# A change to a kernel

A Trainium2 kernel in raw Bass. Each change is traced through the code before it is run; then its result is given, and at the end why.

## The inputs

From the reference program:

~~~python
kernel_name = 'mk_xattn_ffn_d2_seqx_r4_33d37f'
~~~

The reference program's inputs, by name, type and shape:

~~~text
x: float32 [8, 256, 256]
ctx_1024: float32 [8, 256, 256]
L0_xattn_ln1_w: float32 [256]
L0_xattn_ln1_b: float32 [256]
L0_xattn_ln2_w: float32 [256]
L0_xattn_ln2_b: float32 [256]
L0_xattn_Wq: float32 [256, 1024]
L0_xattn_Wkv: float32 [256, 2048]
L0_xattn_Wo: float32 [1024, 256]
L0_ffn_w_router: float32 [16, 256]
L0_ffn_gate_up_proj: float32 [16, 256, 1024]
L0_ffn_down_proj: float32 [16, 512, 256]
L0_ffn_w_gate: float32 [512, 256]
L0_ffn_w_up: float32 [512, 256]
L0_ffn_w_down: float32 [256, 512]
L1_xattn_Wq: float32 [256, 256]
L1_xattn_bq: float32 [256]
L1_xattn_Wk: float32 [256, 256]
L1_xattn_bk: float32 [256]
L1_xattn_Wv: float32 [256, 256]
L1_xattn_bv: float32 [256]
L1_xattn_Wo: float32 [256, 256]
L1_xattn_bo: float32 [256]
L1_ffn_gate_w: float32 [8, 256]
L1_ffn_w_gate: float32 [8, 1024, 256]
L1_ffn_w_up: float32 [8, 1024, 256]
L1_ffn_w_down: float32 [8, 256, 1024]
~~~

## The kernel

This version passes the check below. Parts that the changes do not touch are left out, as marked.

~~~python
import math
from contextlib import ExitStack
import concourse.bass as bass
from concourse import mybir
F32 = mybir.dt.float32
F32R = mybir.dt.float32r
BF16 = mybir.dt.bfloat16
I32 = mybir.dt.int32
U32 = mybir.dt.uint32
ALU = mybir.AluOpType
ACT = mybir.ActivationFunctionType
AX = mybir.AxisListType
P = 128
EPS = 1e-5
# ... lines 15 to 18 left out
        self.eng, self.sem, self.n = eng, sem, 0
# ... lines 20 to 26 left out
def wait(eng, sem, value):
    if not isinstance(value, int) or value > 0:
        eng.wait_ge(sem, value)
# ... lines 30 to 42 left out
def attend_latents(nc, g, io):
    NB, S, D, KC = g.NB, g.S, g.D, g.KC
    N = 2 * S
    NC = N // P
    DH = 64
    PAIRS, GROUPS = 8, 4
    INNER = PAIRS * P
    QSCALE = 1.0 / DH ** 0.5
    with ExitStack() as ctx:
        def sb(name, shape, dt=F32):
            return ctx.enter_context(nc.sbuf_tensor(name, shape, dt))
        def psum(name, shape):
            return ctx.enter_context(nc.psum_tensor(name, shape, F32))
        def sem(name):
            return ctx.enter_context(nc.semaphore(name))
        ctx_in, lat, xn = sb("a_ctx_in", [P, 2, D]), sb("a_lat", [P, 2, D]), sb("a_xn", [P, 4, D])
        stats, mv, rstd = sb("a_stats", [P, 6, 6]), sb("a_mv", [P, 6, 2]), sb("a_rstd", [P, 6])
        var, tmp, guess = sb("a_var", [P, 4]), sb("a_tmp", [P, 4]), sb("a_guess", [P, 4], I32)
        affine, zeros = sb("a_affine", [P, 4, KC]), sb("a_zeros", [P, D])
        full = sb("a_full", [P, KC, N])
# ... lines 63 to 69 stand in the diff
        q_hh = [sb(f"a_q_hh{i}", [P, 2, S], F32R) for i in range(2)]
        q_l = [sb(f"a_q_l{i}", [P, 2, S], F32R) for i in range(2)]
        halves = [slice(0, DH), slice(DH, P)]
# ... lines 73 to 78 stand in the diff
        o_h, o_l = sb("a_o_h", [P, PAIRS, S], F32R), sb("a_o_l", [P, PAIRS, S], F32R)
        scores = [psum(f"a_s{i}", [P, N]) for i in range(2)]
        turned_p = [psum(f"a_t{i}", [P, NC, P]) for i in range(2)]
        out_p, k_p, v_p = psum("a_out_p", [P, 2, S]), psum("a_k_p", [P, N]), psum("a_v_p", [P, 2, 2 * P])
        q_p = psum("a_q_p", [P, N])
        loaded, const_in, zeroed, stored = sem("a_loaded"), sem("a_const_in"), sem("a_zeroed"), sem("a_stored")
        w_in = [sem(f"a_w_in{i}") for i in range(2)]
        wh_set, w_ready, ident_set, chain = sem("a_wh_set"), sem("a_w_ready"), sem("a_ident_set"), sem("a_chain")
        normed, inputs_turned, filled = sem("a_normed"), sem("a_inputs_turned"), sem("a_filled")
# ... lines 88 to 94 left out
        y_done, added = sem("a_y_done"), sem("a_added")
# ... lines 96 to 105 left out
        with nc.Block() as block:
            @block.sync
            def _(sp):
# ... lines 109 to 128 left out
                for i, name in enumerate(("L0_xattn_ln1_w", "L0_xattn_ln1_b", "L0_xattn_ln2_w", "L0_xattn_ln2_b")):
                    sp.dma_start(affine[:, i, :], io[name]).then_inc(const_in, 16)
# ... lines 131 to 133 left out
                for i in range(2, PIECES + OUT_PIECES):
                    load_piece(i)
# ... lines 136 to 144 stand in the diff
                    pool.wait_ge(kvh_set, KC * b + kc + 1)
                    pool.tensor_tensor(kvT_l[bp][:, kc, :], full[:, kc, :], kvT_h[bp][:, kc, :],
                                       ALU.subtract).then_inc(kvl_set, 1)
                def low_o(b, r):
                    pool.wait_ge(oh_set, PAIRS * b + r + 1)
                    pool.tensor_tensor(o_l[:, r, :], o_full[r % 4][:, :], o_h[:, r, :], ALU.subtract).then_inc(ol_set, 1)
# ... lines 151 to 163 left out
                def step(b, bp, first, last):
                    for r in range(PAIRS):
                        if r in (5, 6) and last < 2:
                            low_kv(b + 1, 1 - bp, r - 5)
                        if r >= 2:
                            low_o(b, r - 2)
                        elif not first:
                            low_o(b - 1, PAIRS + r - 2)
# ... lines 172 to 226 left out
                def turn(b, r, j):
                    s = PAIRS * b + r
                    pe.wait_ge(exp_set, 4 * s + j + 1)
                    wait(pe, odd_set if j % 2 else even_set, 2 * s + j // 2)
                    for c in range(NC):
                        ins = pe.transpose(turned_p[j % 2][:, c, :], probs[j][:, c * P:(c + 1) * P], g.ident[:, :])
                    ins.then_inc(t_done, 1)
# ... lines 234 to 396 left out
                high_o(NB - 1, PAIRS - 2)
                high_o(NB - 1, PAIRS - 1)
# ... lines 399 to 405 stand in the diff
                    link(dve.tensor_scalar(guess[:, 0:n], guess[:, 0:n], -1, 0x5f3759df, ALU.mult, ALU.add))
                def newton(n, src, dst, half):
# ... lines 408 to 413 left out
                def prepare(b, part):
# ... lines 415 to 452 left out
                    elif part == 18:
# ... lines 454 to 456 left out
                        ins.then_inc(normed, 1)
                def fill(b, kc):
                    dve.wait_ge(inputs_turned, KC * b + kc + 1)
                    wait(dve, kvl_set, KC * (b - 1) + kc + 1)
                    for which in range(2):
                        at = slice(which * S, (which + 1) * S)
# ... lines 463 to 468 stand in the diff
                        ins = dve.scalar_tensor_tensor(q_l[r % 2][half, h, :], q_p[half, 0:S], QSCALE,
                                                       q_hh[r % 2][half, h, :], ALU.mult, ALU.subtract)
# ... lines 471 to 491 left out
                def set_out(b, r):
# ... lines 493 to 495 left out
                    dve.tensor_copy(inverse_T[:, :], out_p[:, 1, :]).then_inc(invT_set, 1)
                    dve.wait_ge(invT_set, s + 1)
# ... lines 498 to 509 stand in the diff
                        if prev:
                            invert(*prev)
# ... lines 512 to 540 left out
                batches(dve, NB, step)
                invert(NB - 1, PAIRS - 1)
# ... lines 543 to 548 stand in the diff
            return [ctx.enter_context(nc.sbuf_tensor(f"{name}_{what}{i}", shape, dt)) for i in range(2)]
        def sem(what):
            return ctx.enter_context(nc.semaphore(f"{name}_{what}"))
        self.g = g
        NT = g.NT
        def of_tiles(what, shape):
            return ctx.enter_context(nc.sbuf_tensor(f"{name}_{what}", shape, F32))
        self.stats, self.mv = of_tiles("stats", [P, NT, 6]), of_tiles("mv", [P, NT, 2])
        self.std, self.rstd, self.tmp = of_tiles("std", [P, NT]), of_tiles("rstd", [P, NT]), of_tiles("tmp", [P, NT])
        self.xn = sb("xn", [P, 2, g.D], F32)
        self.full = sb("full", [P, g.KC, g.S], F32)
        self.have_var, self.have_std, self.normed = sem("have_var"), sem("have_std"), sem("normed")
        self.turned, self.filled = sem("turned"), sem("filled")
        self.high, self.low, self.chain = sem("high"), sem("low"), sem("chain")
# ... lines 563 to 572 left out
    def root(self, act):
        act.wait_ge(self.have_var, 1)
        act.activation(self.std[:, :], self.mv[:, :, 1], ACT.Sqrt, bias=self.g.eps[:, 0:1]).then_inc(self.have_std, 1)
    def apply(self, dve, b, par):
        wait(dve, self.turned, b - 1)
        for t in range(2):
            ins = dve.tensor_scalar(self.xn[par][:, t, :], self.g.x[:, bass.ds(2 * b + t, 1), :],
                                    self.mv[:, bass.ds(2 * b + t, 1), 0:1], self.rstd[:, bass.ds(2 * b + t, 1)],
                                    ALU.subtract, ALU.mult)
        ins.then_inc(self.normed, 1)
    def turn(self, pe, b, par):
        pe.wait_ge(self.normed, b + 1)
        wait(pe, self.filled, b - 1)
        for kc in range(self.g.KC):
            for t in range(2):
                ins = pe.transpose(self.ps[par][:, kc, t * P:(t + 1) * P],
                                   self.xn[par][:, t, kc * P:(kc + 1) * P], self.g.ident[:, :])
        ins.then_inc(self.turned, 1)
    def fill(self, dve, b, par):
        dve.wait_ge(self.turned, b + 1)
        dve.tensor_copy(self.full[par][:, :, :], self.ps[par][:, :, :]).then_inc(self.filled, 1)
    def take_high(self, act, b, par):
        act.wait_ge(self.filled, b + 1)
        act.activation(self.g.xT_h[:, :, bass.ds(b * self.g.S, self.g.S)], self.full[par][:, :, :],
                       ACT.Copy).then_inc(self.high, 1)
    def take_low(self, pool, b, par):
        at = bass.ds(b * self.g.S, self.g.S)
        pool.wait_ge(self.high, b + 1)
        pool.tensor_tensor(self.g.xT_l[:, :, at], self.full[par][:, :, :], self.g.xT_h[:, :, at],
                           ALU.subtract).then_inc(self.low, 1)
def batches(eng, NB, step):
    def body(i, first, last):
# ... lines 605 to 693 stand in the diff
            return ctx.enter_context(nc.sbuf_tensor(name, shape, dt))
        def psum(name, shape):
            return ctx.enter_context(nc.psum_tensor(name, shape, F32))
        def sem(name):
            return ctx.enter_context(nc.semaphore(name))
        top, score = sb("r_top", [P, NT]), sb("r_score", [P, NT])
        order, first = sb("r_order", [P, E]), sb("r_first", [P, NT])
        hot, hot_b = sb("r_hot", [P, NT, E]), sb("r_hot_b", [P, NT, E], BF16)
        before_w, ones_w = sb("r_before_w", [P, P], BF16), sb("r_ones_w", [P, P], BF16)
        within, sums = sb("r_within", [P, NT, E]), [sb(f"r_sums{i}", [P, NT, E]) for i in range(2)]
# ... lines 704 to 712 left out
        rows, rowsT = [sb(f"e_rows{i}", [P, D]) for i in range(AHEAD)], [sb(f"e_rowsT{i}", [P, KC, P]) for i in range(2)]
        w_in, w_out = [sb(f"e_w_in{i}", [P, KC, 2 * F]) for i in range(AHEAD)], [sb(f"e_w_out{i}", [P, FC, D]) for i in range(AHEAD)]
        e_silu, e_hidden = [sb(f"e_silu{i}", [P, FC, P]) for i in range(2)], [sb(f"e_hidden{i}", [P, FC, P]) for i in range(2)]
        result = [sb(f"e_result{i}", [P, D]) for i in range(2)]
        stats, mv = sb("g_stats", [P, TILES, 6]), sb("g_mv", [P, TILES, 2])
# ... lines 718 to 731 stand in the diff
        high, low, summed, added = sem("s_high"), sem("s_low"), sem("s_summed"), sem("s_added")
# ... lines 733 to 737 left out
        stored = [sem(f"e_stored{i}") for i in range(2)]
        routed = [sem(f"g_routed{i}") for i in range(GROUPS)]
        rstd_set, normed = sem("g_rstd_set"), sem("g_normed")
        turned, xh_set, xl_set = sem("g_turned"), sem("g_xh_set"), sem("g_xl_set")
        raw_in, raw_set, wh_set, wl_set = sem("g_raw_in"), sem("g_raw_set"), sem("g_wh_set"), sem("g_wl_set")
# ... lines 743 to 746 left out
        with nc.Block() as block:
            @block.sync
            def _(sp):
                def load_weights(j):
# ... lines 751 to 753 left out
                    sp.dma_start(w_in[q][:, :, :], in_dram[:, bass.ds(expert, 1), :, :]).then_inc(w_in_in[q], 16)
                    wait(sp, e_summed, j - AHEAD + 1)
                    sp.dma_start(w_out[q][:, :, :], out_dram[:, bass.ds(expert, 1), :, :]).then_inc(w_out_in[q], 16)
# ... lines 757 to 764 stand in the diff
                sp.dma_start(g.bias_o[:, :], io["L1_xattn_bo"].partition_broadcast(P)).then_inc(raw_in, 16)
                sp.wait_ge(blocks_set, 1)
                load_weights(0)
                sp.wait_ge(hidden_set, FC * EARLY - 4)
                load_weights(1)
                sp.wait_ge(scattered, 16 * NT)
                for j in range(AHEAD):
                    load_rows(j)
                sp.wait_ge(hidden_set, FC * EARLY)
                load_weights(2)
                for j in range(AHEAD, BLOCKS):
                    load_rows(j)
# ... lines 777 to 782 stand in the diff
                          allow_small_or_imprecise_dtypes=True).then_inc(const_set, 1)
# ... lines 784 to 788 left out
                for t in range(NT):
                    pool.wait_ge(scaled, t + 1)
                    pool.indirect_dma_start(g.rows_in[:, :], bass.IndirectOffsetOnAxis(ap=g.row_of[:, t:t + 1], axis=0),
# ... lines 792 to 798 stand in the diff
                for par in range(2):
                    pool.wait_ge(stored[par], 16 * len(range(par, BLOCKS, 2)))
                for t in range(NT):
                    if t < TILES * EARLY:
                        pool.wait_ge(added, t // TILES + 1)
# ... lines 804 to 809 left out
            def _(pe):
# ... lines 811 to 819 left out
                def down(grp):
                    pe.wait_ge(low, FC * (grp + 1))
                    wait(pe, added, grp)
                    passes = [(h, w, c) for c in range(FC)
                              for h, w in ((hid_h, sw_h), (hid_h, sw_l), (hid_l, sw_h))]
                    for t in range(TILES):
                        for k, (h, w, c) in enumerate(passes):
# ... lines 827 to 837 stand in the diff
                    pe.wait_ge(hot_set, 1)
# ... lines 839 to 861 left out
                def turn_sums(b):
                    pe.wait_ge(normed, b + 1)
                    wait(pe, xl_set, b - 1)
                    for kc in range(KC):
                        for t in range(2):
# ... lines 867 to 875 stand in the diff
                turn_rows(0)
# ... lines 877 to 886 left out
                contract(BLOCKS - 1)
# ... lines 888 to 894 stand in the diff
            @block.scalar
            def _(act):
# ... lines 897 to 904 left out
                def weigh_rows(tiles):
                    for t in tiles:
                        act.activation(g.xn[:, t, :], g.xn[:, t, :], ACT.Copy, scale=score[:, t:t + 1]).then_inc(scaled, 1)
# ... lines 908 to 911 left out
                def apply(b):
                    grp = b // 2
                    act.wait_ge(rstd_set, grp + 1)
                    wait(act, turned, b - 1)
                    for t in range(2):
                        i = b % 2 * 2 + t
                        ins = act.activation(xn[b % 2][:, t, :], g.x[:, 2 * b + t, :], ACT.Identity,
                                             bias=shift[grp % 2][:, i:i + 1], scale=rstd[grp % 2][:, i:i + 1])
                    ins.then_inc(normed, 1)
# ... lines 921 to 941 stand in the diff
                    act.activation(e_silu[j % 2][:, :, :], gate_ps[j % 2][:, :].rearrange("p (c t) -> p c t", t=P),
# ... lines 943 to 956 left out
            def _(dve):
# ... lines 958 to 960 left out
                def along(ap, n):
                    return ap.unsqueeze(2).to_broadcast([P, ap.shape[-1], n])
                def running(bufs, at, n):
                    src, k = 0, 1
                    while k < n:
# ... lines 966 to 968 left out
                        src, k = 1 - src, 2 * k
                    return bufs[src]
# ... lines 971 to 979 stand in the diff
                        link(dve.tensor_tensor(hot[:, :, :], hot[:, :, :], along(first[:, :], E), ALU.is_equal))
                        dve.tensor_copy(hot_b[:, :, :], hot[:, :, :]).then_inc(hot_set, 1)
# ... lines 982 to 1004 left out
                    elif part == 4:
                        link(dve.tensor_tensor(past[:, :, :], along(block_start[:, :], E), over(end[:, :], BLOCKS), ALU.is_ge))
                        link(dve.tensor_reduce(block_f[:, :], past[:, :, :], AX.X, ALU.add))
                        link(dve.tensor_scalar(block_f[:, :], block_f[:, :], float(E - 1), None, ALU.min))
# ... lines 1009 to 1017 stand in the diff
                    dve.tensor_tensor(hidden[n % 2][:, :], up_ps[n % 2][:, :], silu[n % 2][:, :], ALU.mult).then_inc(hidden_set, 1)
# ... lines 1019 to 1024 stand in the diff
                        dve.wait_ge(routed[grp], 16 * TILES)
                    for i in range(2):
                        at = slice(grp * TILES + 2 * i, grp * TILES + 2 * i + 2)
                        ins = dve.tensor_tensor(g.x[:, at, :], g.x[:, at, :], sum_ps[i][:, :, :], ALU.add)
                    ins.then_inc(added, 1)
# ... lines 1030 to 1033 left out
                def normalise(grp):
# ... lines 1035 to 1049 left out
                    for _ in range(3):
# ... lines 1051 to 1054 left out
                        src = dst
                    dve.scalar_tensor_tensor(shift[grp % 2][:, :], mv[:, :, 0], -1.0, dst, ALU.mult, ALU.mult).then_inc(rstd_set, 1)
                def low_x(b):
# ... lines 1058 to 1069 stand in the diff
                add(EARLY - 1)
                set_rowsT(0)
# ... lines 1072 to 1084 left out
                normalise(1)
                for b in range(NB):
# ... lines 1087 to 1093 stand in the diff
    NB, S, D, KC = g.NB, g.S, g.D, g.KC
    HEADS, DH, PAD = 16, 16, 32
    FOUR, STEPS, PER = 4, 8, P // DH
    with ExitStack() as ctx:
        def sb(name, shape, dt=F32):
            return ctx.enter_context(nc.sbuf_tensor(name, shape, dt))
        def psum(name, shape):
            return ctx.enter_context(nc.psum_tensor(name, shape, F32))
        def sem(name):
            return ctx.enter_context(nc.semaphore(name))
# ... lines 1104 to 1123 left out
        ctx_in, zeroed, chain, mask_set = sem("h_ctx_in"), sem("h_zeroed"), sem("h_chain"), sem("h_mask_set")
# ... lines 1125 to 1131 left out
        y_done, added, biased = sem("h_y_done"), sem("h_added"), sem("h_biased")
# ... lines 1133 to 1135 left out
            def _(sp):
                for b in range(NB):
                    wait(sp, ctxl_set, b)
                    sp.dma_start(ctx_raw[:, :, :], ctx_dram[:, :, b * S:(b + 1) * S]).then_inc(ctx_in, 16)
# ... lines 1140 to 1420 left out
def norm_and_gate(nc, g, io):
    NB, S, KC, E = g.NB, g.S, g.KC, g.E2
    with ExitStack() as ctx:
        def sem(name):
            return ctx.enter_context(nc.semaphore(name))
        gate = ctx.enter_context(nc.sbuf_tensor("k_gate", [P, KC, E], F32))
        logit_ps = [ctx.enter_context(nc.psum_tensor(f"k_logit{i}", [P, 2, E], F32)) for i in range(2)]
        gate_in, logit_done, logit_set, kept = sem("k_gate_in"), sem("k_logit_done"), sem("k_logit_set"), sem("k_kept")
        stored = sem("k_stored")
        norm = Norm(ctx, nc, g, "k")
# ... lines 1431 to 1433 left out
            def _(sp):
                sp.dma_start(gate[:, :, :], io["L1_ffn_gate_w_T"].rearrange("(c p) e -> p c e", p=P)).then_inc(gate_in, 16)
                sp.dma_start(io["out"].rearrange("b (t p) d -> p (b t) d", p=P), g.x[:, :, :]).then_inc(stored, 16)
                for b in range(NB):
                    sp.wait_ge(kept, b + 1)
                    sp.dma_start(xn_rows[:, b, :, :], g.xn[:, 2 * b:2 * b + 2, :]).then_inc(stored, 16)
                sp.wait_ge(stored, 16 * NB + 16)
            @block.scalar
            def _(act):
                def take_logits(b, par):
                    act.wait_ge(logit_done, b + 1)
                    act.activation(g.logits2[:, :, bass.ds(b, 1), :].rearrange("p t b e -> p t (b e)"),
                                   logit_ps[par][:, :, :], ACT.Copy).then_inc(logit_set, 1)
                def step(b, par, first, last):
                    act.wait_ge(norm.normed, b + 1)
                    act.activation(g.xn[:, bass.ds(2 * b, 2), :], norm.xn[par][:, :, :], ACT.Copy).then_inc(kept, 1)
                    if not first:
                        take_logits(b - 1, 1 - par)
                norm.root(act)
                batches(act, NB, step)
                take_logits(NB - 1, 1)
# ... lines 1455 to 1464 left out
                def step(b, par, first, last):
                    norm.turn(pe, b, par)
                    if not first:
                        route(b - 1, 1 - par)
# ... lines 1469 to 1474 left out
                def fill(b, par):
                    wait(dve, logit_done, b - 1)
                    norm.fill(dve, b, par)
                def step(b, par, first, last):
                    wait(dve, kept, b - 1)
                    norm.apply(dve, b, par)
                    if not first:
                        fill(b - 1, 1 - par)
# ... lines 1483 to 1502 left out
def choose_and_run(nc, g, io):
    NB, S, D, KC, E, SLOTS = g.NB, g.S, g.D, g.KC, g.E2, g.SLOTS
    ROWS = NB * E
    CHUNKS = g.I // P
    N = NB * SLOTS
    TILES = N // P
    W = 2 * KC * P + D
    RAWS = 4
    with ExitStack() as ctx:
        def sb(name, shape, dt=F32):
            return ctx.enter_context(nc.sbuf_tensor(name, shape, dt))
        def psum(name, shape):
            return ctx.enter_context(nc.psum_tensor(name, shape, F32))
        def sem(name):
            return ctx.enter_context(nc.semaphore(name))
# ... lines 1518 to 1527 left out
        rows = sb("n_rows", [P, TILES, D])
        xin_h, xin_l = [sb(f"n_xin_h{i}", [P, KC, N], F32R) for i in range(2)], [sb(f"n_xin_l{i}", [P, KC, N], F32R) for i in range(2)]
        raw = [sb(f"n_raw{i}", [P, W]) for i in range(RAWS)]
# ... lines 1531 to 1536 left out
        sum_ps = [psum(f"n_sum{i}", [P, 2, D]) for i in range(TILES // 2)]
# ... lines 1538 to 1541 left out
        listed, chain = sem("t_listed"), sem("t_chain")
        raw_in = [sem(f"n_raw_in{i}") for i in range(RAWS)]
        wh_set, wl_set, gated, upped = sem("n_wh_set"), sem("n_wl_set"), sem("n_gated"), sem("n_upped")
        silu_set, hidden_set, high, low = sem("n_silu_set"), sem("n_hidden_set"), sem("n_high"), sem("n_low")
# ... lines 1546 to 1550 left out
        def along(ap):
            return ap.unsqueeze(2).to_broadcast([P, 2 * NB, E])
        with nc.Block() as block:
            @block.sync
            def _(sp):
                for c in range(E * CHUNKS):
                    wait(sp, wl_set, c - RAWS + 1)
                    sp.dma_start(raw[c % RAWS][:, :], io["L1_ffn_w"][c // CHUNKS, c % CHUNKS, :, :]
                                 ).then_inc(raw_in[c % RAWS], 16)
# ... lines 1560 to 1596 left out
                def high_w(c):
                    act.wait_ge(raw_in[c % RAWS], 16 * (c // RAWS + 1))
                    wait(act, downed, c - RAWS + 1)
                    act.activation(w_h[c % RAWS][:, :], raw[c % RAWS][:, :], ACT.Copy).then_inc(wh_set, 1)
# ... lines 1601 to 1742 left out
        def _(sp):
            for first, last in runs:
                sp.sem_clear(range(first, last + 1))
def program(nc, io):
    g = Shared()
    g.NB, g.S, g.D = io["x"].shape
    g.KC, g.NT = g.D // P, g.NB * g.S // P
    g.E, _, two_f = io["L0_ffn_gate_up_proj"].shape
    g.F = two_f // 2
    g.BLOCKS = g.NT + g.E - 1
    g.E2, chunks = io["L1_ffn_w"].shape[:2]
    g.I, g.SLOTS = chunks * P, g.S // g.E2 * 2
# ... lines 1755 to 1757 left out
    with ExitStack() as whole:
        def keep(ctx, name, shape, dt=F32):
            return ctx.enter_context(nc.sbuf_tensor(name, shape, dt))
        g.x = keep(whole, "x", [P, g.NT, g.D])
# ... lines 1762 to 1770 stand in the diff
            g.w_l = [keep(ctx, f"w2_l{i}", [P, g.KC, g.D], F32R) for i in range(3)]
            g.out_h = keep(ctx, "out2_h", [P, g.KC, g.D], F32R)
            g.out_l = keep(ctx, "out2_l", [P, g.KC, g.D], F32R)
            g.bias_q, g.bias_k = keep(ctx, "bias_q", [P, g.KC]), keep(ctx, "bias_k", [P, g.KC])
# ... lines 1775 to 1786 stand in the diff
            clear_semaphores(nc)
        g.logits2 = keep(whole, "logits2", [P, 2, g.NB, g.E2])
        g.affinity = keep(whole, "affinity", [P, 2, g.NB * g.E2])
        with ExitStack() as ctx:
            g.xn = keep(ctx, "xn3", [P, g.NT, g.D])
            norm_and_gate(nc, g, io)
            clear_semaphores(nc)
# ... lines 1794 to 1813 left out
    down = a["L1_ffn_w_down"].reshape(e, d, i // P, P).transpose(0, 2, 3, 1)
# ... lines 1815 to 1822 left out
    arrays, io = {}, {}
    for name, a in lay_out(inputs).items():
        arrays[f"in_{name}"] = a
        io[name] = nc.dram_tensor(f"in_{name}", a.shape, mybir.dt.from_np(a.dtype), kind="ExternalInput").ap()
# ... lines 1827 to 1829 left out
~~~

## The check

Each version is built for the chip and then run in the instruction-level simulator with its race detector on. The run must end, and the outputs must be finite and agree with the reference within bounds. A version can fail by a data race, a semaphore race, a deadlock, NaN or inf, wrong values, a read of memory that it has not written, or a refusal by the build. The simulator fills memory that was never written with NaN and refuses most reads of bytes that still belong to an earlier tile.

## Change 1, to the kernel above

~~~diff
--- before.py
+++ after.py
@@ -63,7 +63,7 @@
         kvT_h = [sb(f"a_kvT_h{i}", [P, KC, N], F32R) for i in range(2)]
         kvT_l = [sb(f"a_kvT_l{i}", [P, KC, N], F32R) for i in range(2)]
         PIECES, OUT_PIECES = GROUPS, 2
-        raw = [sb(f"a_raw{i}", [P, 3 * KC * N // 2]) for i in range(2)]
+        raw = g.spare
         w_h, w_l = sb("a_w_h", [P, 3, KC, INNER], F32R), sb("a_w_l", [P, 3, KC, INNER], F32R)
         out_h, out_l = sb("a_out_h", [P, PAIRS, D], F32R), sb("a_out_l", [P, PAIRS, D], F32R)
         k_hl = [[sb(f"a_k_hl{i}{h}", [P, N], F32R) for h in range(2)] for i in range(2)]
@@ -73,6 +73,8 @@
         v = [sb(f"a_v{i}", [P, NC, 2 * P]) for i in range(2)]
         probs = [sb(f"a_p{i}", [P, N]) for i in range(4)]
         probsT = [[sb(f"a_pT{i}{h}", [P, NC, S]) for h in range(2)] for i in range(2)]
+        done, next_stats, next_mv = sb("a_done", [P, 2, D]), sb("a_next_stats", [P, 2, 6]), sb("a_next_mv", [P, 2, 2])
+        next_var, next_tmp, next_guess = sb("a_next_var", [P, 2]), sb("a_next_tmp", [P, 2]), sb("a_next_guess", [P, 2], I32)
         negmax, total, inverse = sb("a_negmax", [P, 4]), sb("a_total", [P, 2, 2, 2]), sb("a_inverse", [P, 2, 2, 2])
         inverses = [sb(f"a_inverses{i}", [P, 2, 2, DH]) for i in range(2)]
         inverse_T, o_full = sb("a_inverse_T", [P, S]), [sb(f"a_o{i}", [P, S]) for i in range(4)]
@@ -136,9 +138,15 @@
                 sp.wait_ge(zeroed, 3)
                 sp.dma_start(g.rows_in.rearrange("(j p) d -> p j d", p=P),
                              zeros[:, :].unsqueeze(1).to_broadcast([P, g.BLOCKS, D])).then_inc(stored, 16)
+                sp.wait_ge(w_ready, PIECES + OUT_PIECES)
+                for i, (w, name) in enumerate(zip(g.shared_raw, ("gate", "up"))):
+                    sp.dma_start(w, io[f"L0_ffn_w_{name}_T"].rearrange("(c p) n -> p c n", p=P)).then_inc(stored, 16)
+                down_dram = io["L0_ffn_w_down_T"].rearrange("(i c p) n -> p i c n", i=2, p=P)
+                for i, w in enumerate(g.shared_raw[2:]):
+                    sp.dma_start(w, down_dram[:, i]).then_inc(stored, 16)
                 with sp.Fori(2, NB) as b:
                     load(b)
-                sp.wait_ge(stored, 16)
+                sp.wait_ge(stored, 16 * 5)
             @block.gpsimd
             def _(pool):
                 def low_kv(b, bp, kc):
@@ -399,7 +407,7 @@
             @block.vector
             def _(dve):
                 link = Chain(dve, chain)
-                PARTS = 19
+                PARTS, MEASURES = 19, 9
                 def seed_root(n):
                     link(dve.tensor_scalar(var[:, 0:n], mv[:, 0:4, 1] if n == 4 else mv[:, 4:6, 1], EPS, None, ALU.add))
                     link(dve.tensor_scalar(guess[:, 0:n], var[:, 0:n].bitcast(I32), 1, None, ALU.logical_shift_right))
@@ -463,6 +471,30 @@
                         ins = dve.tensor_scalar(full[:, kc, at], q_p[:, at], affine[:, 2 * which, kc:kc + 1],
                                                 affine[:, 2 * which + 1, kc:kc + 1], ALU.mult, ALU.add)
                     ins.then_inc(filled, 1)
+                def measure(b, part):
+                    at = bass.ds(2 * b, 2)
+                    rstd_of = g.rstd[:, at]
+                    if part == 0:
+                        for t in range(2):
+                            ins = dve.bn_stats(next_stats[:, t, :], done[:, t, :])
+                        link(ins)
+                    elif part == 1:
+                        for t in range(2):
+                            ins = dve.bn_aggr(next_mv[:, t, :], next_stats[:, t, :])
+                        link(ins)
+                        dve.tensor_copy(g.mean[:, at], next_mv[:, :, 0])
+                        link(dve.tensor_scalar(next_var[:, :], next_mv[:, :, 1], EPS, None, ALU.add))
+                    elif part == 2:
+                        link(dve.tensor_scalar(next_guess[:, :], next_var[:, :].bitcast(I32), 1, None, ALU.logical_shift_right))
+                        link(dve.tensor_scalar(next_guess[:, :], next_guess[:, :], -1, 0x5f3759df, ALU.mult, ALU.add))
+                    else:
+                        src = next_guess[:, :].bitcast(F32) if part < 5 else rstd_of
+                        if part % 2:
+                            link(dve.tensor_tensor(next_tmp[:, :], src, src, ALU.mult))
+                            link(dve.tensor_tensor(next_tmp[:, :], next_tmp[:, :], next_var[:, :], ALU.mult))
+                        else:
+                            link(dve.tensor_scalar(next_tmp[:, :], next_tmp[:, :], -0.5, 1.5, ALU.mult, ALU.add))
+                            link(dve.tensor_tensor(rstd_of, src, next_tmp[:, :], ALU.mult))
                 def low_q(b, r):
                     dve.wait_ge(qh_set, PAIRS * b + r + 1)
                     for h, half in enumerate(halves):
@@ -498,12 +530,16 @@
                     dve.tensor_tensor(o_full[r % 4][:, :], out_p[:, 0, :], inverse_T[:, :], ALU.mult).then_inc(o_set, 1)
                 def add(b):
                     dve.wait_ge(y_done, b + 1)
-                    rows = g.x[:, bass.ds(2 * b, 2), :]
-                    dve.tensor_tensor(rows, rows, q_p[:, :].rearrange("p (t d) -> p t d", t=2), ALU.add).then_inc(added, 1)
+                    rows, sums = g.x[:, bass.ds(2 * b, 2), :], q_p[:, :].rearrange("p (t d) -> p t d", t=2)
+                    link(dve.tensor_tensor(done[:, :, :], rows, sums, ALU.add))
+                    dve.tensor_tensor(rows, rows, sums, ALU.add).then_inc(added, 1)
                 def step(b, bp, first, last):
                     def between(r, j):
-                        if last < 2 and 4 * r + j < PARTS:
-                            prepare(b + 1, 4 * r + j)
+                        if 4 * r + j < PARTS:
+                            if last < 2:
+                                prepare(b + 1, 4 * r + j)
+                        elif not first and 4 * r + j < PARTS + MEASURES:
+                            measure(b - 1, 4 * r + j - PARTS)
                     for r in range(PAIRS):
                         prev, nxt = before(b, r, first), after(b, r, bp, last)
                         maximum(b, r, 0)
@@ -543,6 +579,8 @@
                 set_odd(NB - 1, PAIRS - 1, 3)
                 set_out(NB - 1, PAIRS - 1)
                 add(NB - 1)
+                for part in range(MEASURES):
+                    measure(NB - 1, part)
 class Norm:
     def __init__(self, ctx, nc, g, name):
         def sb(what, shape, dt):
@@ -605,89 +643,13 @@
         step(2 * i, 0, first, 1 if last else 0)
         step(2 * i + 1, 1, False, 2 if last else 0)
     unrolled(eng, NB // 2, body)
-def norm_and_route(nc, g, io):
-    NB, KC, E = g.NB, g.KC, g.E
-    with ExitStack() as ctx:
-        def sem(name):
-            return ctx.enter_context(nc.semaphore(name))
-        router = ctx.enter_context(nc.sbuf_tensor("c_router", [P, KC, E], F32))
-        logit_ps = [ctx.enter_context(nc.psum_tensor(f"c_logit{i}", [P, 2, E], F32)) for i in range(2)]
-        r_in, logit_done, logit_set, kept = sem("c_r_in"), sem("c_logit_done"), sem("c_logit_set"), sem("c_kept")
-        raw = [ctx.enter_context(nc.sbuf_tensor(f"c_raw{i}", w.shape, F32)) for i, w in enumerate(g.shared_h)]
-        raw_in, wh_set, wl_set = [sem(f"c_raw_in{i}") for i in range(3)], sem("c_wh_set"), sem("c_wl_set")
-        norm = Norm(ctx, nc, g, "c")
-        with nc.Block() as block:
-            @block.sync
-            def _(sp):
-                for i, name in enumerate(("gate", "up", "down")):
-                    sp.dma_start(raw[i][:, :, :], io[f"L0_ffn_w_{name}_T"].rearrange("(c p) n -> p c n", p=P)).then_inc(raw_in[i], 16)
-                sp.dma_start(router[:, :, :], io["L0_ffn_w_router_T"].rearrange("(c p) e -> p c e", p=P)).then_inc(r_in, 16)
-            @block.gpsimd
-            def _(pool):
-                for i in range(3):
-                    pool.wait_ge(wh_set, i + 1)
-                    pool.tensor_tensor(g.shared_l[i][:, :, :], raw[i][:, :, :], g.shared_h[i][:, :, :], ALU.subtract).then_inc(wl_set, 1)
-                batches(pool, NB, lambda b, par, first, last: norm.take_low(pool, b, par))
-            @block.scalar
-            def _(act):
-                def keep(b, par):
-                    act.wait_ge(norm.normed, b + 1)
-                    act.activation(g.xn[:, bass.ds(2 * b, 2), :], norm.xn[par][:, :, :], ACT.Copy).then_inc(kept, 1)
-                def take_logits(b, par):
-                    act.wait_ge(logit_done, b + 1)
-                    act.activation(g.logits[:, bass.ds(2 * b, 2), :], logit_ps[par][:, :, :],
-                                   ACT.Copy).then_inc(logit_set, 1)
-                def step(b, par, first, last):
-                    keep(b, par)
-                    if not first:
-                        norm.take_high(act, b - 1, 1 - par)
-                        take_logits(b - 1, 1 - par)
-                for i in range(3):
-                    act.wait_ge(raw_in[i], 16)
-                    act.activation(g.shared_h[i][:, :, :], raw[i][:, :, :], ACT.Copy).then_inc(wh_set, 1)
-                norm.root(act)
-                batches(act, NB, step)
-                norm.take_high(act, NB - 1, 1)
-                take_logits(NB - 1, 1)
-            @block.tensor
-            def _(pe):
-                def route(b, par):
-                    pe.wait_ge(norm.filled, b + 1)
-                    wait(pe, logit_set, b - 1)
-                    for t in range(2):
-                        for kc in range(KC):
-                            ins = pe.matmul(logit_ps[par][:, t, :], norm.full[par][:, kc, t * P:(t + 1) * P],
-                                            router[:, kc, :], start=(kc == 0), stop=(kc == KC - 1))
-                    ins.then_inc(logit_done, 1)
-                def step(b, par, first, last):
-                    norm.turn(pe, b, par)
-                    if not first:
-                        route(b - 1, 1 - par)
-                pe.wait_ge(r_in, 16)
-                batches(pe, NB, step)
-                route(NB - 1, 1)
-            @block.vector
-            def _(dve):
-                link = Chain(dve, norm.chain)
-                def fill(b, par):
-                    wait(dve, norm.low, b - 1)
-                    wait(dve, logit_done, b - 1)
-                    norm.fill(dve, b, par)
-                def step(b, par, first, last):
-                    wait(dve, kept, b - 1)
-                    norm.apply(dve, b, par)
-                    if not first:
-                        fill(b - 1, 1 - par)
-                norm.moments(dve, link)
-                batches(dve, NB, step)
-                fill(NB - 1, 1)
 def run_mixture(nc, g, io):
     NB, S, NT, E, D, KC, F, BLOCKS = g.NB, g.S, g.NT, g.E, g.D, g.KC, g.F, g.BLOCKS
     FC = F // P
     N = 512
     TILES = N // P
     GROUPS = NT // TILES
-    EARLY = 3
+    EARLY = 4
     AHEAD = 3
     with ExitStack() as ctx:
         def sb(name, shape, dt=F32):
@@ -718,14 +680,20 @@
         var, tmp, guess = sb("g_var", [P, TILES]), sb("g_tmp", [P, TILES]), sb("g_guess", [P, TILES], I32)
         rstd, shift = [sb(f"g_rstd{i}", [P, TILES]) for i in range(2)], [sb(f"g_shift{i}", [P, TILES]) for i in range(2)]
         xn = [sb(f"g_xn{i}", [P, 2, D]) for i in range(2)]
-        raw = [sb(f"g_raw{i}", [P, KC, D]) for i in range(4)]
+        raw = [w[:, i * KC * D:(i + 1) * KC * D].rearrange("p (c n) -> p c n", c=KC) for w in g.spare for i in range(2)]
+        router, router_h, router_l = (sb(f"r_router{i}", [P, KC, E], dt) for i, dt in enumerate((F32, F32R, F32R)))
+        SPLITS = [(g.shared_h[i][:, :, :], g.shared_l[i][:, :, :], g.shared_raw[i]) for i in range(2)]
+        SPLITS += [(g.shared_h[2][:, 2 * i:2 * i + 2, :], g.shared_l[2][:, 2 * i:2 * i + 2, :], g.shared_raw[2 + i]) for i in range(2)]
         splits = [(g.w_h[i], g.w_l[i]) for i in range(3)] + [(g.out_h, g.out_l)]
         gate_ps, up_ps = [psum(f"m_gate{i}", [P, N]) for i in range(2)], [psum(f"m_up{i}", [P, N]) for i in range(2)]
         sum_ps = [psum(f"m_sum{i}", [P, 2, D]) for i in range(2)]
         small = [psum(f"m_small{i}", [P, KC, S]) for i in range(2)]
         count_ps, total_ps = (small[0][:, i, :].rearrange("p (t e) -> p t e", e=E) for i in range(2))
+        logits = sum_ps[1][:, 0, :].rearrange("p (t e) -> p t e", e=E)
         rowsT_ps, result_ps = small[0][:, :, 0:P], small[1][:, 0, :]
         const_set, ones_set, hot_set, counted = sem("r_const_set"), sem("r_ones_set"), sem("r_hot_set"), sem("r_counted")
+        r_in, sh_set, sl_set, rh_set, rl_set = sem("r_in"), sem("s_sh_set"), sem("s_sl_set"), sem("r_rh_set"), sem("r_rl_set")
+        x_normed, x_turned, x_high, x_low, logits_done = sem("x_normed"), sem("x_turned"), sem("x_high"), sem("x_low"), sem("r_logits_done")
         top_set, score_set, scaled = sem("r_top_set"), sem("r_score_set"), sem("r_scaled")
         row_set, blocks_set, scattered, chain = sem("r_row_set"), sem("r_blocks_set"), sem("r_scattered"), sem("r_chain")
         gated, upped, silu_set, hidden_set = sem("s_gated"), sem("s_upped"), sem("s_silu_set"), sem("s_hidden_set")
@@ -757,8 +725,10 @@
                 def load_rows(j):
                     wait(sp, rows_turned, j - AHEAD + 1)
                     sp.dma_start(rows[j % AHEAD][:, :], rows_dram[:, j, :]).then_inc(rows_in[j % AHEAD], 16)
+                sp.dma_start(router[:, :, :], io["L0_ffn_w_router_T"].rearrange("(c p) e -> p c e", p=P)).then_inc(r_in, 16)
+                sp.wait_ge(sl_set, 4)
                 for dst, name in zip(raw, ("Wq", "Wk", "Wv", "Wo")):
-                    sp.dma_start(dst[:, :, :], io[f"L1_xattn_{name}_T"].rearrange("(c p) n -> p c n", p=P)).then_inc(raw_in, 16)
+                    sp.dma_start(dst, io[f"L1_xattn_{name}_T"].rearrange("(c p) n -> p c n", p=P)).then_inc(raw_in, 16)
                 sp.dma_start(g.bias_q[:, :], io["L1_xattn_bq"]).then_inc(raw_in, 16)
                 sp.dma_start(g.bias_k[:, :], io["L1_xattn_bk"]).then_inc(raw_in, 16)
                 sp.dma_start(g.bias_v[:, :], io["L1_xattn_bv"].partition_broadcast(P)).then_inc(raw_in, 16)
@@ -777,6 +747,13 @@
                     load_weights(j)
             @block.gpsimd
             def _(pool):
+                for i in range(len(SPLITS)):
+                    high_w, low_w, raw_w = SPLITS[i]
+                    pool.wait_ge(sh_set, i + 1)
+                    pool.tensor_tensor(low_w, raw_w, high_w, ALU.subtract).then_inc(sl_set, 1)
+                    if i == 1:
+                        pool.wait_ge(rh_set, 1)
+                        pool.tensor_tensor(router_l[:, :, :], router[:, :, :], router_h[:, :, :], ALU.subtract).then_inc(rl_set, 1)
                 pool.iota(order[:, :], [[-1, E]], base=E, channel_multiplier=0,
                           allow_small_or_imprecise_dtypes=True).then_inc(const_set, 1)
                 pool.iota(block_start[:, :], [[P, BLOCKS]], base=0, channel_multiplier=0,
@@ -792,7 +769,7 @@
                                             g.xn[:, t, :], None).then_inc(scattered, 16)
                 for n, (high_w, low_w) in enumerate(splits):
                     pool.wait_ge(wh_set, n + 1)
-                    pool.tensor_tensor(low_w[:, :, :], raw[n][:, :, :], high_w[:, :, :], ALU.subtract).then_inc(wl_set, 1)
+                    pool.tensor_tensor(low_w[:, :, :], raw[n], high_w[:, :, :], ALU.subtract).then_inc(wl_set, 1)
                 for j in range(BLOCKS):
                     pool.wait_ge(result_set, j + 1)
                     pool.dma_start(results_dram[:, j, :], result[j % 2][:, :]).then_inc(stored[j % 2], 16)
@@ -827,11 +804,48 @@
                             ins = pe.matmul(sum_ps[t // 2][:, t % 2, :], h[:, c, t * P:(t + 1) * P], w[2][:, c, :],
                                             start=(k == 0), stop=(k == len(passes) - 1))
                     ins.then_inc(summed, 1)
+                def turn_x(b):
+                    pe.wait_ge(x_normed, b + 1)
+                    wait(pe, x_low, b - 1)
+                    for kc in range(KC):
+                        for t in range(2):
+                            ins = pe.transpose(small[b % 2][:, kc, t * P:(t + 1) * P],
+                                               g.xn[:, 2 * b + t, kc * P:(kc + 1) * P], g.ident[:, :])
+                    ins.then_inc(x_turned, 1)
+                def find_logits(b):
+                    pe.wait_ge(x_low, b + 1)
+                    for t in range(2 * b, 2 * b + 2):
+                        at = slice(t * P, (t + 1) * P)
+                        passes = [(x, w, kc) for kc in range(KC)
+                                  for x, w in ((g.xT_h, router_h), (g.xT_h, router_l), (g.xT_l, router_h))]
+                        for k, (x, w, kc) in enumerate(passes):
+                            ins = pe.matmul(logits[:, t, :], x[:, kc, at], w[:, kc, :], start=(k == 0), stop=(k == len(passes) - 1))
+                    if b == NB - 1:
+                        ins.then_inc(logits_done, 1)
                 def shared(n, first):
                     wait(pe, hidden_set, n - 1)
+                    if n % FC == 0 and n // FC * 2 < NB:
+                        pe.wait_ge(x_low, 2 * (n // FC) + 2)
+                    if n == 0:
+                        pe.wait_ge(sl_set, 1)
                     product(gate_ps[n % 2], 0, n, gated)
+                    if n < NB // 2:
+                        if n == 0:
+                            pe.wait_ge(rl_set, 1)
+                        find_logits(2 * n)
+                        if 2 * n + 2 < NB:
+                            turn_x(2 * n + 2)
+                    if n == 0:
+                        pe.wait_ge(sl_set, 2)
                     product(up_ps[n % 2], 1, n, upped)
+                    if n < NB // 2:
+                        find_logits(2 * n + 1)
+                        if 2 * n + 3 < NB:
+                            turn_x(2 * n + 3)
                     if n % FC == 0 and n > first:
+                        if n == FC:
+                            pe.wait_ge(sl_set, 4)
+                            pe.wait_ge(hot_set, 1)
                         down(n // FC - 1)
                 def count():
                     pe.wait_ge(const_set, 3)
@@ -867,9 +881,11 @@
                             ins = pe.transpose(small[b % 2][:, kc, t * P:(t + 1) * P],
                                                xn[b % 2][:, t, kc * P:(kc + 1) * P], g.ident[:, :])
                     ins.then_inc(turned, 1)
+                turn_x(0)
+                turn_x(1)
                 for n in range(FC * EARLY):
                     shared(n, 0)
-                    if n == 0:
+                    if n == FC:
                         count()
                 down(EARLY - 1)
                 pe.wait_ge(row_set, 1)
@@ -888,7 +904,8 @@
                 pe.wait_ge(e_hidden_set, BLOCKS)
                 for n in range(FC * EARLY, FC * GROUPS):
                     shared(n, FC * EARLY)
-                down(GROUPS - 1)
+                if EARLY < GROUPS:
+                    down(GROUPS - 1)
                 pe.wait_ge(result_set, BLOCKS)
                 for b in range(NB):
                     turn_sums(b)
@@ -921,21 +938,38 @@
                 def high_x(b):
                     act.wait_ge(turned, b + 1)
                     act.activation(g.xT_h[:, :, b * S:(b + 1) * S], small[b % 2][:, :, :], ACT.Copy).then_inc(xh_set, 1)
+                def high_w(i):
+                    act.activation(SPLITS[i][0], SPLITS[i][2], ACT.Copy).then_inc(sh_set, 1)
+                def take_high(b):
+                    act.wait_ge(x_turned, b + 1)
+                    act.activation(g.xT_h[:, :, b * S:(b + 1) * S], small[b % 2][:, :, :], ACT.Copy).then_inc(x_high, 1)
+                high_w(0)
+                act.wait_ge(r_in, 16)
+                act.activation(router_h[:, :, :], router[:, :, :], ACT.Copy).then_inc(rh_set, 1)
+                take_high(0)
+                high_w(1)
+                take_high(1)
+                high_w(2)
+                high_w(3)
                 for n in range(FC * EARLY):
                     silu_of(n)
-                    if n == 0:
+                    if 2 * n + 2 < NB:
+                        take_high(2 * n + 2)
+                    if n == 4:
                         act.wait_ge(top_set, 1)
                         act.activation(score[:, :], top[:, :], ACT.Sigmoid).then_inc(score_set, 1)
                     high_of(n)
-                    if n == 0:
+                    if 2 * n + 3 < NB:
+                        take_high(2 * n + 3)
+                    if n == 4:
                         act.wait_ge(score_set, 1)
-                    if n < 4:
-                        weigh_rows(range(n * NT // 4, (n + 1) * NT // 4))
-                    else:
-                        if n == 4:
+                    if n in range(4, 8):
+                        weigh_rows(range((n - 4) * NT // 4, (n - 3) * NT // 4))
+                    elif n >= 8:
+                        if n == 8:
                             act.wait_ge(raw_set, 1)
-                        if n - 4 < len(splits):
-                            act.activation(splits[n - 4][0][:, :, :], raw[n - 4][:, :, :], ACT.Copy).then_inc(wh_set, 1)
+                        if n - 8 < len(splits):
+                            act.activation(splits[n - 8][0][:, :, :], raw[n - 8], ACT.Copy).then_inc(wh_set, 1)
                 for j in range(BLOCKS):
                     act.wait_ge(e_gated, j + 1)
                     wait(act, e_hidden_set, j - 1)
@@ -971,9 +1005,10 @@
                 upto, end = sums[(NT - 1).bit_length() % 2], ends[(E - 1).bit_length() % 2]
                 def route(part):
                     if part == 0:
-                        dve.tensor_reduce(top[:, :], g.logits[:, :, :], AX.X, ALU.max).then_inc(top_set, 1)
+                        dve.wait_ge(logits_done, 1)
+                        dve.tensor_reduce(top[:, :], logits, AX.X, ALU.max).then_inc(top_set, 1)
                         dve.wait_ge(top_set, 1)
-                        link(dve.tensor_tensor(hot[:, :, :], g.logits[:, :, :], along(top[:, :], E), ALU.is_equal))
+                        link(dve.tensor_tensor(hot[:, :, :], logits, along(top[:, :], E), ALU.is_equal))
                         dve.wait_ge(const_set, 3)
                         link(dve.tensor_tensor(hot[:, :, :], hot[:, :, :], over(order[:, :], NT), ALU.mult))
                         link(dve.tensor_reduce(first[:, :], hot[:, :, :], AX.X, ALU.max))
@@ -1009,9 +1044,22 @@
                         dve.tensor_copy(g.block_expert[:, :], block_f[:, :]).then_inc(blocks_set, 1)
                 def scale_queries():
                     dve.wait_ge(raw_in, 16 * 8)
-                    dve.tensor_scalar(raw[0][:, :, :], raw[0][:, :, :], 1.0 / D ** 0.5, None, ALU.mult)
+                    dve.tensor_scalar(raw[0], raw[0], 1.0 / D ** 0.5, None, ALU.mult)
                     dve.tensor_scalar(g.bias_q[:, :], g.bias_q[:, :], 1.0 / D ** 0.5, None, ALU.mult).then_inc(raw_set, 1)
+                def apply(b):
+                    for t in range(2 * b, 2 * b + 2):
+                        ins = dve.tensor_scalar(g.xn[:, t, :], g.x[:, t, :], g.mean[:, t:t + 1], g.rstd[:, t:t + 1],
+                                                ALU.subtract, ALU.mult)
+                    ins.then_inc(x_normed, 1)
+                def take_low(b):
+                    dve.wait_ge(x_high, b + 1)
+                    at = slice(b * S, (b + 1) * S)
+                    dve.tensor_tensor(g.xT_l[:, :, at], small[b % 2][:, :, :], g.xT_h[:, :, at], ALU.subtract).then_inc(x_low, 1)
                 def shared(n):
+                    if 2 * n + 2 < NB:
+                        take_low(2 * n + 2)
+                        if 2 * n + 4 < NB:
+                            apply(2 * n + 4)
                     dve.wait_ge(silu_set, n + 1)
                     dve.wait_ge(upped, n + 1)
                     wait(dve, low, n - 1)
@@ -1019,6 +1067,10 @@
                     dve.wait_ge(high, n + 1)
                     dve.tensor_tensor(hid_l[:, n % FC, :], hidden[n % 2][:, :], hid_h[:, n % FC, :],
                                       ALU.subtract).then_inc(low, 1)
+                    if 2 * n + 3 < NB:
+                        take_low(2 * n + 3)
+                        if 2 * n + 5 < NB:
+                            apply(2 * n + 5)
                 def add(grp):
                     dve.wait_ge(summed, grp + 1)
                     if grp >= EARLY:
@@ -1058,12 +1110,17 @@
                     dve.wait_ge(xh_set, b + 1)
                     at = slice(b * S, (b + 1) * S)
                     dve.tensor_tensor(g.xT_l[:, :, at], small[b % 2][:, :, :], g.xT_h[:, :, at], ALU.subtract).then_inc(xl_set, 1)
-                route(0)
+                for b in range(2):
+                    apply(b)
+                for b in range(2):
+                    take_low(b)
+                for b in range(2, 4):
+                    apply(b)
                 for n in range(FC * EARLY):
                     shared(n)
-                    if n < 4:
-                        route(n + 1)
-                    elif n == 4:
+                    if n in range(3, 8):
+                        route(n - 3)
+                    elif n == 8:
                         scale_queries()
                     if n % FC == 1 and n > FC:
                         add(n // FC - 1)
@@ -1087,7 +1144,7 @@
                     low_x(b)
                     grp = b // 2 + 2
                     if b % 2 and grp < GROUPS:
-                        if grp == GROUPS - 1:
+                        if grp >= EARLY:
                             add(grp)
                         normalise(grp)
 def attend_context(nc, g, io):
@@ -1762,9 +1819,15 @@
         g.ident, g.eps = keep(whole, "ident", [P, P]), keep(whole, "eps", [P, 1])
         g.row_of = keep(whole, "row_of", [P, g.NT], U32)
         g.block_expert = keep(whole, "block_expert", [P, g.BLOCKS], I32)
-        attend_latents(nc, g, io)
-        clear_semaphores(nc)
-        with ExitStack() as ctx:
+        g.mean, g.rstd = keep(whole, "mean", [P, g.NT]), keep(whole, "rstd", [P, g.NT])
+        ctx = ExitStack()
+        with ctx:
+            g.spare = [keep(ctx, f"spare{i}", [P, 3 * g.KC * g.S]) for i in range(2)]
+            half = g.KC * g.F
+            g.shared_raw = [w[:, 0:half].rearrange("p (c n) -> p c n", c=g.KC) for w in g.spare]
+            g.shared_raw += [w[:, half:].rearrange("p (c n) -> p c n", c=2) for w in g.spare]
+            attend_latents(nc, g, io)
+            clear_semaphores(nc)
             g.xT_h = keep(ctx, "xT_h", [P, g.KC, g.NB * g.S], F32R)
             g.xT_l = keep(ctx, "xT_l", [P, g.KC, g.NB * g.S], F32R)
             g.w_h = [keep(ctx, f"w2_h{i}", [P, g.KC, g.D], F32R) for i in range(3)]
@@ -1775,12 +1838,9 @@
             g.bias_v, g.bias_o = keep(ctx, "bias_v", [P, g.D]), keep(ctx, "bias_o", [P, g.D])
             with ExitStack() as inner:
                 g.xn = keep(inner, "xn", [P, g.NT, g.D])
-                g.logits = keep(inner, "logits", [P, g.NT, g.E])
                 shapes = ([P, g.KC, g.F], [P, g.KC, g.F], [P, g.F // P, g.D])
                 g.shared_h = [keep(inner, f"shared_h{i}", shape, F32R) for i, shape in enumerate(shapes)]
                 g.shared_l = [keep(inner, f"shared_l{i}", shape, F32R) for i, shape in enumerate(shapes)]
-                norm_and_route(nc, g, io)
-                clear_semaphores(nc)
                 run_mixture(nc, g, io)
                 clear_semaphores(nc)
             attend_context(nc, g, io)
~~~

### Trace

1. Hunks in order.
 - attend_latents: `raw = g.spare`; new `done`, `next_*` buffers.
 - sync: waits `w_ready`, four loads into `g.shared_raw` on `stored`; final wait 80.
 - vector: `measure` (9 parts), `add` writes `done`, `between` altered, tail measures.
 - `norm_and_route` removed; EARLY 3 to 4.
 - run_mixture: `raw` views of `g.spare`, router and its splits, `logits` in `sum_ps[1]`, new semaphores.
 - sync, pool, PE, ACT, DVE: x turned, split and routed inside the shared expert loop.
 - program: `g.mean`, `g.rstd`, `g.spare`, lifetimes.

2. Sizes. From `load`-style shapes: wo `out` and q_p `[P, N]` rearranged with t=2 give N=2D; N=2S, so D=S=256, KC=2, N=512, NC=4. Old raw was `3*KC*N//2` = 1536 floats; spare is `3*KC*S` = 1536. These match. `half = KC*F`; the remainder is 1536-2F, viewed with c=2. The `down` view is `(i c p) n` with i=2, p=128, so F = 2*2*128 = 512 (FC=4, consistent with `shared_h[2][:, 2*i:2*i+2, :]`). half=1024, remainder 512 = 2*256. It fits. `raw` views: i*512..(i+1)*512 for i=0,1, on each of two spares: four views of [P,2,256]. `for w in g.spare for i in range(2)` is inside a list in a function and touches only local names in its later iterables, so it is legal.

3. Sync loads into spare. `sp.wait_ge(w_ready, PIECES + OUT_PIECES)` is 6. Who reads raw in attend_latents? The high split (`wh_set`) and the low split. The lines that increment `w_ready` are left out; its name and count suggest the last low part of each piece. The `wh_set` name precedes it, and pieces 2 to 5 reuse the slots. No unseen line is blamed. The loads sit before `Fori(2, NB)`, which delays the loads of batch 2 onwards only; weights are ready before batch 0 needs them, so no cycle arises. `stored` now receives five increments of 16 and the only wait is 80, the full sum. Is DMA order or partial filling a danger? At 80 all have landed.

4. `measure` on DVE. `add(b)` writes `done` through `link`, then `rows` with `added`. Does the second tensor_tensor overwrite rows read by the first? Link waits on the chain increment, so the first is complete. `measure(b-1)` runs at 4r+j from 19 to 27 in step b. When does `add(b-1)` occur in step b? It must be before slot 19, r=4, j=3. The place of `add` is in omitted lines (`before(b, r, first)` and surroundings); old code had low_kv at r 5, 6 and the q_p bank shared with fills from `prepare`/`fill`. It is unseen. Parts: 0 stats; 1 aggr, link on last, copy mean, link var. The copy to `g.mean` carries no increment and reads `next_mv`, which the next batch rewrites many linked operations later, in order on the same queue; a later linked op on DVE completes after it. The first of two `bn_stats` is also covered by the second's increment, as the queue is strict FIFO. Part 2: shift then `*-1 + 0x5f3759df` as in `seed_root`. Parts 3,4,5,6,7,8: three Newton steps; part 3 and 4 src is guess, part<5; part 5 src is rstd_of. Odd computes src²·var; even computes 1.5-0.5·tmp then src·tmp into rstd. Correct. In part 7/8 in-place rstd is elementwise. Float constant for the integer op is the same as before.

5. `between` range: 4r+j reaches 27 with r=6, j=3; r runs to 7, so all nine parts are met if j covers 0..3. For `b` a runtime register, `bass.ds(2*b, 2)` of b-1 is in line with `g.x[:, bass.ds(2 * b, 2), :]`. `first` with b=0 is skipped; b=NB-1 has its tail.

6. `g.xT_h` and others are allocated after attend_latents within ctx, as before; spare outlives it. In the old version the inner run also held Norm only in its own scope. In run_mixture new SBUF is three router buffers; raw (4×2 KiB) is dropped while spare (12 KiB) is added, growth about 4 KiB; g.logits is gone. The total cannot be formed from printed lines. In attend_latents added space is `done` 2 KiB plus small. The prior total there includes: ctx_in, lat, xn 2+2+4 KiB, full 4, kvT 16, raw 12, w_h/w_l 3·2·1024·4=24 KiB each, out 8+8, g.x NT·1 KiB; it is not completed here.

7. PSUM. gate 2, up 2, sum 2, small 2: eight banks. `logits = sum_ps[1][:, 0, :]` rearranged `(t e)` with 256 columns: NT·E = 256, so for NT=16, E=16, NB=8. GROUPS=4, BLOCKS=31. Groups: `count_ps` likewise uses 256. Then `EARLY = 4` = GROUPS; FC*EARLY = 16.

8. PE order. turn_x(0), turn_x(1) into small 0,1. n=0: `n % FC == 0 and n//FC*2 < 8` waits x_low ≥ 2, then sl_set≥1, gate, rl_set≥1, find_logits(0), turn_x(2) (waits x_normed 3, x_low 1), sl_set 2, up, find_logits(1), turn_x(3). n=1: find_logits(2) waits x_low 3. n=3: find_logits(6), 7. n=4: wait x_low 4; gate; up; sl_set 4, hot_set 1, down(0). Shared group of N=512 columns needs batches 0,1 for n 0..3; batches 2,3 for n=4: x_low 4. n=12 needs 8. Good.

9. DVE order. apply 0,1; take_low 0,1; apply 2,3; shared(0): take_low(2), apply(4), wait silu/upped, hidden, low, take_low(3), apply(5). Does take_low(2) deadlock? It needs x_high 3, i.e. ACT take_high(2) after silu_of(0), which needs gated 1 and turn_x(2), both issued before up; turn_x(2) needs x_normed 3, done. `upped` 1 needs sl_set 2: ACT high_w(1) comes before. take_low(3): x_high 4: ACT take_high(3) after high_of(0), needing hidden_set 1, given by DVE before. PE turn_x(3) follows find_logits(1). n=1: PE shared(1) `wait(hidden_set, 0)`; find_logits(2) needs x_low 3; turn_x(4) needs x_normed 5: apply(4) done. n=2: turn_x(6) needs apply(6) in shared(1), fine. n=3: 2n+2=8, none.

10. Initial ordering: ACT high_w(0), router, take_high(0), high_w(1), take_high(1), high_w(2), (3). Pool: splits 0,1, then rh_set, router_l, then 2, 3. Closed without a cycle. high_w lacks a DMA wait, but `stored` 80 was taken in the preceding block.

11. Bank hazards. small[0] reused by turn_x(2) after x_low 1; DVE's take_low and ACT's take_high on one bank are chained by x_high. count() at n==4 writes small[0]: the last readers are take_low(6), x_low 7; find_logits(7) waited x_low 8. Good. Logits in sum_ps[1]: find_logits matmuls use start=(k==0) over disjoint columns, each group closed before the next starts, so cleared bits lose nothing. Reader: route(0) waits `logits_done` 1, at DVE n=3. down(0) writes sum_ps[1] after hot_set, which follows both logits reads by DVE. ACT does not read logits. Good.

12. DVE route(0) at n=3 waits logits_done from PE n=3: find_logits(7), requiring x_low 8. take_low(7) comes in shared(2) (2n+3=7). Fine. It waits const_set 3 from pool, after sl parts, which need ACT only. down(0) also needs low 4 and wl; `wait(added, grp)` 0. PE n=4: shared(4) product before down waits hidden_set 3. hot_set ← route(0) after shared(3), whose upped 4 was already given. count after n=4; route(1) after DVE shared(4): counted comes later from PE after down(0), no reverse need. ACT at n=4: top_set 1 from route(0). Fine.

13. scaled rows: `weigh_rows` overwrites g.xn in place on ACT at n=4..7, while turn_x reads g.xn on PE. take_high(7) at n=2 on ACT waited x_turned 8, so reads are complete. g.xn writes by DVE apply precede through x_normed and x_turned. score needs top. n=4 waits `score_set`. Closed.

14. hidden / hid buffers: `hid_h[:, n % FC]` reuse: old guards by `summed` in omitted lines. At n=4, high_of(4) waits summed 1, if so guarded, from down(0), inside PE shared(4) after up(4). DVE shared(4) waits high 5; route(0) has been issued already, so hot_set is met. No cycle. add at `n % FC == 1 and n > FC`: n=5 → add(0); PE down(1) at n=8 waits added 1. n=9 add(1), n=13 add(2); down(3) waits added 3. `add(EARLY-1)`=add(3) afterwards. add overwrites g.x of group 0 at n=5: apply's reads, all issued by n=1, are covered through x_normed, PE's x_turned, ACT's x_high and DVE's wait in take_low.

15. add(grp) with EARLY=4: routed waits skipped for all; `if t < TILES * EARLY` covers all 16 tiles: pool waits added t//4+1 ≤ 4. Indirect gather accumulates into g.x after add. DVE normalise must wait routed; the old `normalise(0)`, (1), (2) faced the same for grp<EARLY, so a `routed` wait sits in left-out lines of normalise. For grp 3: is that wait conditional on `grp < EARLY`? Unseen, parametric in either form. Tail: `if grp >= EARLY: add(grp)` skipped; previously add(3) there. Pool's final gather needs no later PE work. `down` skipped on PE accordingly, and summed/added stay at 4.

16. Sync: `hidden_set, FC*EARLY - 4` = 12, then scattered 256, hidden 16. Scatter needs row_set from route(4) at n=7, pool's wl waits after scatter. load_weights(1) waits blocks_set; order holds. raw loads: after sl_set 4 all shared_raw readers (ACT high, Pool low) are done, the pool minuend read implies ACT through sh_set. `raw_in` count 8: four weights and four biases = 128, matches. ACT n=8..11 splits: raw_set from DVE after shared(8); ACT waits at n=8 after high_of(8). shared(8) on DVE needs high 9, already issued. Good. n≥12: index 4 ignored. raw[0] scaling by DVE waits raw_in 128. xT_h reused by high_x: PE finished via later chain, turn_sums after result_set.

17. Operand rules. `take_low` on DVE has one PSUM input, one SBUF. route's top tensor_reduce reads PSUM, fp32, legal. is_equal has logits in PSUM and top in SBUF, legal. `add`'s two reads: one PSUM. Pool operands are SBUF. Router matmuls: F32R with 16 moving columns, even, legal. Product uses splits, whose precision matches the fp32 approach; routing argmax with three-pass split versus the old fp32 matmul loses roughly low·low terms, about 1e-7 relative, with a slim risk of flipping a near tie. The Trainium skill does not say how wide F32R is.

18. Same-engine chain: DVE `apply` reads g.mean from an earlier block. take_low(1) after take_low(0) are disjoint. In `raw` scaling, `tensor_scalar(raw[0])` without increment is covered by the bias op following it.

19. Weighing. Every wait found has a producer that does not depend on it, and PSUM reuse is closed. The riskiest new access is logits living in `sum_ps[1]`, closed by `pe.wait_ge(hot_set, 1)` before `down(0)`. Residual doubt lies in omitted lines: the position of `add` within a step against `done`, the space total, and near ties in the routing. The forecast is a pass.

Verdict before the run: it passes the check (chance of passing: 71 in 100).

### Result

The version passed the check. It also gave the right result on a Trainium2 chip.

## Why change 1 passed

A near version failed with a data race:

~~~text
RaceCondition: Single-core race (core 0)
READ(x) without proper synchronization with prior op WRITE(x) that updates g_routed3 to 16, but this READ only waited on g_routed3 >= 0. The prior op is SDMA packets on SWDGE queue 0 (qPoolDynamic) engines 0,1,2,3,4,5,6,7,8,9,10,11,12,13,14,15 (#59 on engine 0).
Prior Instruction I-10587 :  PL DMACopy out=[dt.float32@x_set+3072:[[4096, 128], [1, 256]]] in=[dt.float32@rows_out_set:[[256, 3968], [1, 256]], dt.uint32@row_of_set+12:[[16, 128], [1, 1]], R[Pool_last_index_10585]] queue=qPoolDynamic mode=Copy oob_is_err=True cce_op=AluOpType.add single_packet=False ant_dge_precooked=False  update:S[g_routed3]+=16
[cut]
~~~

From that version to this one:

~~~diff
--- before.py
+++ after.py
@@ -1145,5 +1145,5 @@
                     grp = b // 2 + 2
                     if b % 2 and grp < GROUPS:
-                        if grp == GROUPS - 1:
+                        if grp >= EARLY:
                             add(grp)
                         normalise(grp)
~~~

The place most easily broken is the tail of the DVE stream, after `EARLY` becomes 4. `add(EARLY - 1)` already adds group 3, and `add` waits on `routed` only where `grp >= EARLY`, so no call waits now. Pool may issue the accumulating indirect DMAs of tiles 12 to 15 once `added` is 4. The tail must therefore not call `add(3)` again; `if grp >= EARLY:` is false for every `grp < GROUPS`.

The near version kept `if grp == GROUPS - 1:`, true for group 3. That second `add(3)` reads `g.x` with no wait on `g_routed3`. The message fits: `x_set+3072` is 12 × 256, the first tile of group 3, the writer I-10587 adds with `cce_op=AluOpType.add`, and the read "only waited on g_routed3 >= 0". The message does not print the reader, but the one line that differs removes only this second `add(3)`, and the race goes with it; the `tensor_tensor` in `add` is what reads `g.x` there. The `sum_ps` values would also be added twice (not run as a separate failure).

The rule is the message's, and the skill's DMA page agrees: nothing holds bytes between an accumulating DMA's read and its write, so another access must wait for its semaphore. At `EARLY = 3` the old condition was right, because `add(3)` ran once, in the tail, with its `routed` wait.

The trace in hindsight. The forecast was right. Step 15 decided it: it found the `routed` waits skipped for all groups and the tail's `add(grp)` gone. It did not ask what a remaining second `add(3)` would do, and step 19 ranked `logits` in `sum_ps[1]` as the riskiest access instead.

Step 12 is false in "needs low 4 and wl": `down(0)` follows `pe.wait_ge(sl_set, 4)`, and `wl_set` is not waited on there.

Steps 3, 4, 6, 14, 15 and 16 rested on left-out lines: the increments of `w_ready`, the place of `add` in a step, the space total, the `hid_h` guards, the `routed` wait in `normalise`, and the part of `route` that increments `row_set` (step 16 names `route(4)`, where the printed lines show only `blocks_set`). The pass settles the build's space and, for these inputs in the simulator, the ordering and the routing near ties. The chip run gave the right result.

To carry over. When a change moves a threshold such as `EARLY` up to its limit, list every call that the threshold splits between an early and a late place. Check that each index is handled exactly once and that a call whose wait is conditional on the threshold is not left in the late place.
